# A change to a kernel

A Trainium2 kernel in raw Bass. Each change is traced through the code before it is run; then its result is given, and at the end why.

## The inputs

From the reference program:

~~~python
kernel_name = 'mk_flamingo_gated_d1_seqx_r2_6b4097'
~~~

The reference program's inputs, by name, type and shape:

~~~text
x: float32 [16, 224, 512]
ctx_768: float32 [16, 750, 384]
mask_BxS2_bk0: bool [16, 750]
g_xattn: float32 [1]
g_ffn: float32 [1]
L0_xattn_W_q: float32 [512, 512]
L0_xattn_W_k: float32 [384, 512]
L0_xattn_W_v: float32 [384, 512]
L0_xattn_W_o: float32 [512, 512]
L0_xattn_b_o: float32 [512]
L0_ffn_w1: float32 [2048, 512]
L0_ffn_b1: float32 [2048]
L0_ffn_w2: float32 [512, 2048]
L0_ffn_b2: float32 [512]
~~~

## The kernel

This version passes the check below. Parts that the changes do not touch are left out, as marked.

~~~python
from contextlib import ExitStack
import concourse.bass as bass
from concourse import mybir
from concourse.alu_op_type import AluOpType as ALU
ACT = mybir.ActivationFunctionType
AX = mybir.AxisListType
F32 = mybir.dt.float32
F16 = mybir.dt.float16
BF16 = mybir.dt.bfloat16
U8 = mybir.dt.uint8
NB = 16
TQ = 224
HT = TQ // 2
D = 512
KD = D // 128
J = 750
CH = J // 2
NT = 6
KT = J // NT
CD = 384
KC = CD // 128
H = 8
DH = 64
NP = H // 2
NU = 2 * H
F = 2048
KF = F // 128
NF = F // 512
PROBS = 4
WCH = 1024
NW = D * F // 128 // WCH
WS = 64.0
QSCALE = -(DH ** -0.5) / WS
BIG = 1e30
MAGIC = 12582912.0
QMAX = 127.0
EPS = 1e-5
CLIP = 1e-5
STAGE = {}
for _k in ("LC", "LX", "N1", "XN"):
    STAGE[_k] = 2
for _k in ("LM", "CX", "XT", "Q", "QL", "V", "K", "KL", "MB"):
    STAGE[_k] = 1
for _k in ("S", "E", "R", "T", "PV", "PL", "LR", "XB"):
    STAGE[_k] = 0
for _k in ("O", "L2", "L3", "L4", "XQ", "F1", "GE", "GS", "GM", "G2", "GI", "G3", "HT", "F2"):
    STAGE[_k] = -1
STAGE["WA"] = STAGE["WM"] = "weight means"
STAGE["WQ"] = "weight rounding"
STAGE_OF_ITEM = {("S", 0): 1, ("S", 1): 1, ("E", 0): 1, ("E", 1): 1, ("R", 0): 1, ("PV", NP - 1): -1,
                 ("PL", NP - 1): -1}
def stage(kind, n):
    return STAGE_OF_ITEM.get((kind, n), STAGE[kind])
SLOTS = [
    [("S", 2), ("R", 1), ("PV", 3), ("T", 0), ("LM", 0), ("CX", 0), ("XT", 0), ("E", 2), ("PL", 3), ("XT", 1),
     ("CX", 1)],
    [("S", 3), ("R", 2), ("T", 1), ("Q", 0), ("CX", 2), ("O", 0), ("E", 3), ("QL", 0), ("L2", 0)],
    [("S", 4), ("R", 3), ("T", 2), ("O", 1), ("LC", 0), ("L3", 0), ("E", 4), ("K", 0), ("L2", 1), ("KL", 0),
     ("L4", 0)],
    [("S", 5), ("R", 4), ("T", 3), ("K", 1), ("L3", 1), ("V", 0), ("E", 5), ("KL", 1), ("L4", 1), ("LX", 0)],
    [("S", 6), ("R", 5), ("XQ", 0), ("PV", 0), ("T", 4), ("F1", 0), ("E", 6), ("PL", 0), ("F1", 1), ("LR", 0)],
    [("S", 7), ("R", 6), ("T", 5), ("F1", 2), ("F1", 3), ("E", 7), ("GE", 0), ("V", 1)],
    [("S", 8), ("R", 7), ("T", 6), ("K", 2), ("XQ", 1), ("E", 8), ("KL", 2), ("GM", 0), ("Q", 1), ("QL", 1)],
    [("S", 9), ("R", 8), ("T", 7), ("V", 2), ("GS", 0), ("E", 9), ("K", 3), ("KL", 3), ("G2", 0)],
    [("S", 10), ("R", 9), ("PV", 1), ("T", 8), ("GI", 0), ("V", 3), ("E", 10), ("PL", 1)],
    [("S", 11), ("R", 10), ("T", 9), ("G3", 0), ("K", 4), ("F1", 4), ("E", 11), ("KL", 4), ("F1", 5)],
    [("S", 12), ("R", 11), ("T", 10), ("HT", 0), ("HT", 1), ("F1", 6), ("F1", 7), ("E", 12), ("GE", 1),
     ("V", 4), ("N1", 0)],
    [("S", 13), ("R", 12), ("T", 11), ("V", 5), ("E", 13), ("Q", 2), ("QL", 2), ("GM", 1)],
    [("S", 14), ("R", 13), ("PV", 2), ("T", 12), ("GS", 1), ("K", 5), ("E", 14), ("KL", 5), ("PL", 2),
     ("G2", 1), ("XN", 0)],
    [("S", 15), ("R", 14), ("T", 13), ("GI", 1), ("F2", 0), ("MB", 0), ("E", 15), ("XB", 0), ("XB", 1)],
    [("S", 0), ("R", 15), ("T", 14), ("G3", 1), ("K", 6), ("E", 0), ("Q", 3), ("KL", 6), ("QL", 3)],
    [("S", 1), ("R", 0), ("T", 15), ("HT", 2), ("HT", 3), ("K", 7), ("KL", 7), ("E", 1), ("F2", 1)],
]
ITEMS = []
for _n, _slot in enumerate(SLOTS):
    ITEMS += _slot + ([("WA", _n), ("WQ", _n)] if _n < 2 * NW else [])
ITEMS.append(("WM", 0))
GROUPS = [item for item in ITEMS if item[0] in ("O", "XT", "V", "XQ", "F1", "PV", "Q", "K", "HT", "F2")]
RING = 4
BANK = {item: n % RING for n, item in enumerate(GROUPS)}
PER_BATCH = {
    "scores": NU, "turned": 2 * NU, "weighted": NP, "k_proj": 2 * NP, "v_proj": NT, "x_turned": 2,
    "q_proj": NP, "o_proj": 2, "xq_turned": 2, "hidden": 2 * NF, "h_turned": 4, "ffn_out": 2,
    "row_min": NU, "recips": NU, "pt_even": NU, "k_lo": 2 * NP, "q_lo": NP, "xt_lo": 2, "attn_lo": NP,
# ... lines 87 to 93 left out
}
def groups_of(stages):
    return [g for g in GROUPS if stage(*g) in stages]
def last_user(group, stages, before):
    now = groups_of(stages)
    for g in reversed(now[:now.index(group)]):
        if BANK[g] == BANK[group]:
            return g, 0
    for g in reversed(groups_of(before)):
        if BANK[g] == BANK[group]:
            return g, -1
    return None, 0
READ_BY = {
    "O": lambda n: ("x2", n), "XT": lambda n: ("xt_lo", n), "V": lambda n: ("v_out", n),
    "XQ": lambda n: ("xq_t", n), "F1": lambda n: ("h_lin", n), "PV": lambda n: ("attn_lo", n),
    "Q": lambda n: ("q_lo", n), "K": lambda n: ("k_lo", n),
    "HT": lambda n: (("ht_even", "ht_odd")[n % 2], n // 2), "F2": lambda n: ("y", n),
}
FULL = (2, 1, 0, -1)
def stages_of(i):
    once = {-1: ("weight means",), 0: ("weight rounding",)}
    return tuple(s for s in FULL if 0 <= i + s < NB) + once.get(i, ())
LOOP_FROM, LOOP_TO = 2, NB - 2
def build(nc, x_d, ctx_d, mask_d, gx_d, gf_d, wq_d, wk_d, wv_d, wo_d, bo_d, w1_d, b1_d, w2_d, b2_d, out_d):
    with ExitStack() as stack:
        def sb(name, shape, dt):
            return stack.enter_context(nc.sbuf_tensor(name, shape, dt))
        def psum(name, shape, dt):
            return stack.enter_context(nc.psum_tensor(name, shape, dt))
        def sem(name):
            return stack.enter_context(nc.semaphore("s_" + name))
        ps_s = psum("ps_s", [128, 2, 512], F32)
        ps_t = psum("ps_t", [128, 2, 512], F32)
# ... lines 127 to 129 left out
        ones = sb("ones", [128, 128], F32)
        half_neg = sb("half_neg", [128, 2], F32)
        wq = sb("wq", [128, 2, KD, D], F16)
        wk = sb("wk", [128, 2, KC, D], F16)
        wv = sb("wv", [128, 2, KC, D], F16)
        wo = sb("wo", [128, 2, KD, D], F16)
        w1 = sb("w1", [128, KD * F], BF16)
        w2 = sb("w2", [128, KF * D], BF16)
# ... lines 138 to 140 left out
        gbo = sb("gbo", [HT, D], F32)
        gb2 = sb("gb2", [HT, D], F32)
        gate = sb("gate", [HT, 2], F32)
        tgate = sb("tgate", [HT, 2], F32)
        gx_ws = sb("gx_ws", [HT, 1], F32)
        wabs = sb("wabs", [128, 2 * NW], F32)
        wsum = sb("wsum", [128, 2], F32)
        wmean = sb("wmean", [128, 2], F32)
        wthr = sb("wthr", [128, 4], F32)
# ... lines 150 to 171 left out
        xr = sb("xr", [128, 2, 2, D], F32)
# ... lines 173 to 179 left out
        h_sb = sb("h_sb", [128, F], F32)
# ... lines 181 to 183 left out
        d_ctx, d_mask, d_x = sem("d_ctx"), sem("d_mask"), sem("d_x")
        d_k = [sem(f"d_k{n}") for n in range(NP)]
        d_q = [sem(f"d_q{n}") for n in range(NP)]
        d_res = [sem(f"d_res{n}") for n in range(2)]
        d_out = [sem(f"d_out{n}") for n in range(2)]
        d_w = [sem(f"d_w{n}") for n in range(4)]
        d_bias = sem("d_bias")
        d_chunk = [sem(f"d_chunk{n}") for n in range(2)]
        passed = sem("passed")
        consts = sem("consts")
        zeroed = sem("zeroed")
        whi = sem("whi")
        wready = sem("wready")
        gates = sem("gates")
        gscale = sem("gscale")
        gbias = sem("gbias")
        w_abs = sem("w_abs")
        w_sum = sem("w_sum")
        w_total = sem("w_total")
        w_mean = sem("w_mean")
        w_thr = sem("w_thr")
        w_neg = sem("w_neg")
        w_quant = sem("w_quant")
        def count(name, b, n):
            return b * PER_BATCH[name] + (n + 1)
        def need(eng, name, b, n):
            value = count(name, b, n)
            if not isinstance(value, int) or value > 0:
                eng.wait_ge(s[name], value)
        def need_dma(eng, sm, times, b, parity=None):
            value = (b + 1) * (16 * times) if parity is None else (b - parity) * (8 * times) + 16 * times
            if not isinstance(value, int) or value > 0:
                eng.wait_ge(sm, value)
        def settle(eng):
            eng.sem_inc(passed, 1)
        def need_bank(pe, item, i, stages, before):
            last, back = last_user(item, stages, before)
            if last is not None:
                name, n = READ_BY[last[0]](last[1])
                need(pe, name, i + back + stage(*last), n)
        def bodies(eng, emit):
            for i in range(-2, LOOP_FROM):
                emit(i, i % 2, stages_of(i), stages_of(i - 1))
            with eng.Fori(LOOP_FROM // 2, LOOP_TO // 2) as twice:
                emit(twice * 2, 0, FULL, FULL)
                emit(twice * 2 + 1, 1, FULL, FULL)
            for i in range(LOOP_TO, NB + 1):
                emit(i, i % 2, stages_of(i), stages_of(i - 1))
        stage_q = h_sb[:, :].rearrange("p (k n) -> p k n", k=KD)
        stage_k = xr[:, :, :, :].rearrange("p a b n -> p (a b) n")[:, 0:KC, :]
        stage_v = v_sb[:, 1, 0:KC, :]
        stage_o = pt[:, :, :, :].rearrange("p a t q -> p (a t q)")[:, 0:KD * D].rearrange("p (k n) -> p k n", k=KD)
        SPLITS = [(wk, stage_k), (wv, stage_v), (wq, stage_q), (wo, stage_o)]
        def chunk_stage(n):
            return h_sb[:, (n % 2) * WCH:(n % 2 + 1) * WCH]
        def chunk_of(w_1, w_2, n):
            return (w_1, w_2)[n // NW][:, (n % NW) * WCH:(n % NW + 1) * WCH]
        block = stack.enter_context(nc.Block())
        @block.sync
        def _(sp):
            for (_, staged), dram, landed in zip(SPLITS, (wk_d, wv_d, wq_d, wo_d), d_w):
                sp.dma_start(staged, dram[:, :, :]).then_inc(landed, 16)
            def emit(i, par, stages, before):
                for kind, n in ITEMS:
                    if stage(kind, n) not in stages:
                        continue
                    if kind in ("WA", "WQ"):
                        if kind == "WA":
                            if n == 0:
                                sp.wait_ge(wready, len(SPLITS))
                            if n >= 2:
                                sp.wait_ge(w_abs, n - 1)
                        elif n < 2:
                            sp.wait_ge(w_abs, 2 * NW - 1 + n)
                        else:
                            sp.wait_ge(w_quant, n - 1)
                        sp.dma_start(chunk_stage(n), chunk_of(w1_d, w2_d, n)).then_inc(d_chunk[n % 2], 16)
                        continue
                    if kind == "WM":
                        continue
                    b = i + stage(kind, n)
                    p = (par + stage(kind, n)) % 2
                    if kind == "LC":
                        need(sp, "ctx_lo", b - 1, KC - 1)
                        settle(sp)
# ... lines 269 to 272 left out
                        sp.dma_start(xa[:, :, :], x_d[b, :, :, :]).then_inc(d_x, 16)
                    elif kind == "LM":
                        need(sp, "mask_bias", b - 1, 0)
                        settle(sp)
                        sp.dma_start(mask[:, :], mask_d[b, :].partition_broadcast(HT)).then_inc(d_mask, 16)
                    elif kind == "LR":
                        need_dma(sp, d_out[p], 2, b - 2, p)
                        settle(sp)
                        sp.dma_start(xr[0:HT, p, :, :], x_d[b, :, :, :]).then_inc(d_res[p], 16)
                    elif kind == "QL":
                        need(sp, "q_lo", b, n)
                        settle(sp)
                        need(sp, "scores", b - 1, 4 * n + 3)
# ... lines 286 to 300 left out
                    elif kind == "F2":
                        need(sp, "y", b, n)
                        settle(sp)
                        sp.dma_start(out_d[b, :, n, :], xr[0:HT, p, n, :]).then_inc(d_out[p], 16)
                if i_is(i, -2):
                    sp.dma_start(gate[:, 0:1], gx_d[:].partition_broadcast(HT)).then_inc(d_bias, 16)
                    sp.dma_start(gate[:, 1:2], gf_d[:].partition_broadcast(HT)).then_inc(d_bias, 16)
                    sp.dma_start(gbo[:, :], bo_d[:].partition_broadcast(HT)).then_inc(d_bias, 16)
                    sp.dma_start(gb2[:, :], b2_d[:].partition_broadcast(HT)).then_inc(d_bias, 16)
                    sp.dma_start(b1[:, :], b1_d[:].partition_broadcast(HT)).then_inc(d_bias, 16)
            bodies(sp, emit)
            for p in range(2):
                sp.wait_ge(d_out[p], 32 * (NB // 2))
        @block.tensor
        def _(pe):
            pe.wait_ge(consts, 6)
            pe.wait_ge(wready, len(SPLITS))
            def split_product(out, terms, tiles):
                steps = [(t, a, c) for t in range(tiles) for a, c in ((0, 0), (1, 0), (0, 1))]
                for m, (t, a, c) in enumerate(steps):
                    lhs, rhs = terms(a, c, t)
                    mm = nc.tensor.matmul(out, lhs, rhs, start=(m == 0), stop=(m == len(steps) - 1))
                return mm
            def emit(i, par, stages, before):
                for kind, n in ITEMS:
                    if stage(kind, n) not in stages:
                        continue
                    if kind == "WM":
                        pe.wait_ge(w_sum, 1)
                        nc.tensor.matmul(ps_t[:, 0, 0:2], ones[:, :], wsum[:, :], start=True,
                                         stop=True).then_inc(w_total, 1)
                        continue
                    if kind in ("WA", "WQ"):
                        continue
                    b = i + stage(kind, n)
                    p = (par + stage(kind, n)) % 2
                    g = ps_g[BANK[kind, n]] if (kind, n) in BANK else None
                    if g is not None:
                        need_bank(pe, (kind, n), i, stages, before)
                    if kind == "S":
                        h, half = n // 2, n % 2
                        if half == 0 and h % 2 == 0:
                            need_dma(pe, d_q[h // 2], 4, b)
                            need_dma(pe, d_k[h // 2], 4, b)
                        need(pe, "row_min", b, n - 1)
                        for c in range(2):
                            for part in range(2):
                                mm = nc.tensor.matmul(ps_s[0:HT, c, 0:CH],
                                                      q_st[:, h, part, half * HT:(half + 1) * HT],
                                                      k_st[:, h, c * CH:(c + 1) * CH],
                                                      start=(part == 0), stop=(part == 1))
                        mm.then_inc(s["scores"], 1)
                    elif kind == "T":
                        need(pe, "probs", b, n)
                        if n == 0 and i_is(i, 0):
                            pe.wait_ge(w_mean, 1)
                        for c in range(2):
                            need(pe, ("pt_even", "pt_odd")[c], b, n - 1)
                            for t in range(NT // 2):
                                key = (c * (NT // 2) + t) * KT
                                mm = nc.tensor.transpose(ps_t[0:KT, c, t * HT:(t + 1) * HT],
                                                         prob[:, n % PROBS, key:key + KT], ident[0:HT, 0:HT])
                            mm.then_inc(s["turned"], 1)
# ... lines 364 to 390 left out
                    elif kind == "V":
                        need(pe, "ctx_lo", b, KC - 1)
                        split_product(g[0:KT, :], lambda a, c, k: (ctx[:, a, k, n * KT:(n + 1) * KT],
                                                                   wv[:, c, k, :]), KC).then_inc(s["v_proj"], 1)
                    elif kind == "O":
                        need(pe, "attn_lo", b, NP - 1)
                        split_product(g[0:HT, :], lambda a, c, k: (attn[:, a, k, n * HT:(n + 1) * HT],
                                                                   wo[:, c, k, :]), NP).then_inc(s["o_proj"], 1)
                    elif kind == "XQ":
                        need(pe, "xq", b, n)
# ... lines 401 to 405 left out
                    elif kind == "F1":
                        half, f = n // NF, n % NF
                        need(pe, "xq_t", b, half)
                        if n == 0 and i_is(i, 1):
                            pe.wait_ge(w_quant, 2 * NW)
                        for k in range(KD):
                            mm = nc.tensor.matmul(g[0:HT, :], xqt[:, k, :], w1v[:, k, f * 512:(f + 1) * 512],
# ... lines 413 to 423 left out
                    elif kind == "F2":
# ... lines 425 to 428 left out
                                                  start=(k == 0), stop=(k == KF - 1))
                        mm.then_inc(s["ffn_out"], 1)
            bodies(pe, emit)
        @block.vector
        def _(dve):
            dve.memset(half_neg[:, :], -0.5).then_inc(consts, 1)
            for m, (w, staged) in enumerate(SPLITS):
                dve.wait_ge(whi, m + 1)
                nc.vector.scalar_tensor_tensor(out=w[:, 1, :, :], in0=staged, scalar=WS, in1=w[:, 0, :, :],
                                               op0=ALU.mult, op1=ALU.subtract).then_inc(wready, 1)
            dve.wait_ge(gates, 1)
            nc.vector.tensor_scalar(gx_ws[:, :], tgate[:, 0:1], 1.0 / WS, None, ALU.mult).then_inc(gscale, 1)
            nc.vector.tensor_scalar(gbo[:, :], gbo[:, :], tgate[:, 0:1], None, ALU.mult).then_inc(gbias, 1)
            nc.vector.tensor_scalar(gb2[:, :], gb2[:, :], tgate[:, 1:2], None, ALU.mult).then_inc(gbias, 1)
            def emit(i, par, stages, before):
                for kind, n in ITEMS:
                    if stage(kind, n) not in stages:
                        continue
                    if kind == "WM":
                        dve.wait_ge(w_abs, 2 * NW)
                        nc.vector.tensor_reduce(wsum[:, :], wabs[:, :].rearrange("p (a c) -> p a c", a=2), AX.X,
                                                ALU.add).then_inc(w_sum, 1)
                        dve.wait_ge(w_total, 1)
                        nc.vector.tensor_scalar(wmean[:, :], ps_t[:, 0, 0:2], 1.0 / (D * F), CLIP, ALU.mult,
                                                ALU.max).then_inc(w_mean, 1)
                        dve.wait_ge(w_mean, 1)
                        nc.vector.tensor_scalar(wthr[:, 0:2], wmean[:, :], 0.5, None, ALU.mult).then_inc(w_thr, 1)
                        nc.vector.tensor_scalar(wthr[:, 2:4], wmean[:, :], -0.5, None, ALU.mult).then_inc(w_thr, 1)
                        nc.vector.tensor_tensor(gw2[:, :], wmean[0:HT, 1:2], tgate[:, 1:2], ALU.mult)\
                            .then_inc(w_thr, 1)
                        continue
                    if kind == "WQ":
                        m = n // NW
                        dve.wait_ge(d_chunk[n % 2], 16 * (NW + n // 2 + 1))
                        dve.wait_ge(w_thr, 3)
                        if n >= 2:
                            dve.wait_ge(w_quant, n - 1)
                        below = hq[:, (n % 2) * WCH:(n % 2 + 1) * WCH]
                        nc.vector.tensor_scalar(below, chunk_stage(n), wthr[:, 2 + m:3 + m], None,
                                                ALU.is_lt).then_inc(w_neg, 1)
                        dve.wait_ge(w_neg, n + 1)
                        nc.vector.scalar_tensor_tensor(out=chunk_of(w1, w2, n), in0=chunk_stage(n),
                                                       scalar=wthr[:, m:m + 1], in1=below, op0=ALU.is_gt,
                                                       op1=ALU.subtract).then_inc(w_quant, 1)
                        continue
                    if kind == "WA":
                        continue
                    b = i + stage(kind, n)
                    p = (par + stage(kind, n)) % 2
                    g = ps_g[BANK[kind[0] + {"QL": "", "KL": "", "PL": "V"}[kind], n]] \
# ... lines 479 to 491 left out
                    elif kind == "T":
# ... lines 493 to 495 left out
                        nc.vector.tensor_copy(pt[0:KT, h % 2, 0:NT // 2, half * HT:(half + 1) * HT],
                                              ps_t[0:KT, 0, 0:NT // 2 * HT].rearrange("p (t q) -> p t q", q=HT))\
                            .then_inc(s["pt_even"], 1)
                    elif kind == "PL":
                        need(dve, "attn_hi", b, n)
                        nc.vector.tensor_tensor(attn[:, 1, n, :], g[:, 0:TQ], attn[:, 0, n, :], ALU.subtract)\
                            .then_inc(s["attn_lo"], 1)
                    elif kind == "KL":
                        need(dve, "k_hi", b, n)
                        c = n % 2
                        nc.vector.scalar_tensor_tensor(out=k_nat[:, 1, c * CH:(c + 1) * CH], in0=g[:, 0:CH],
                                                       scalar=1.0 / WS, in1=k_nat[:, 0, c * CH:(c + 1) * CH],
                                                       op0=ALU.mult, op1=ALU.subtract).then_inc(s["k_lo"], 1)
                    elif kind == "QL":
                        need(dve, "q_hi", b, n)
# ... lines 511 to 535 left out
                    elif kind == "O":
                        if n == 0 and i_is(i, 1):
                            dve.wait_ge(gscale, 1)
                        need(dve, "o_proj", b, n)
                        need(dve, "x_res", b, n)
# ... lines 541 to 543 left out
                    elif kind == "L2":
                        need(dve, "x2", b, n)
                        need(dve, "x2_mean", b - 1, n)
                        nc.vector.bn_stats(st2[:, n, :], xr[0:HT, p, n, :]).then_inc(s["x2_stats"], 1)
                        need(dve, "x2_stats", b, n)
                        settle(dve)
# ... lines 550 to 554 left out
                        nc.vector.tensor_reduce(sm2[:, n, 2:3], xc[:, n, :], AX.X, ALU.max,
                                                apply_absolute_value=True).then_inc(s["x2_max"], 1)
                    elif kind == "L3":
                        need(dve, "x2_rstd", b, n)
# ... lines 559 to 562 left out
                        nc.vector.tensor_scalar(sm2[:, n, 4:5], sm2[:, n, 3:4], 1.0 / QMAX, wmean[0:HT, 0:1],
                                                ALU.mult, ALU.mult).then_inc(s["x2_scale"], 1)
                        nc.vector.reciprocal(sm2[:, n, 5:6], sm2[:, n, 3:4]).then_inc(s["x2_rec"], 1)
                        need(dve, "x2_rec", b, n)
                        nc.vector.tensor_scalar(sm2[:, n, 6:7], sm2[:, n, 5:6], sm2[:, n, 1:2], QMAX, ALU.mult,
                                                ALU.mult).then_inc(s["x2_mult"], 1)
                    elif kind == "L4":
                        need(dve, "x2_mult", b, n)
# ... lines 571 to 580 left out
                    elif kind == "F1":
# ... lines 582 to 585 left out
                        nc.vector.scalar_tensor_tensor(out=h_sb[0:HT, f * 512:(f + 1) * 512], in0=g[0:HT, :],
                                                       scalar=sm2[:, half, 4:5], in1=b1[:, f * 512:(f + 1) * 512],
                                                       op0=ALU.mult, op1=ALU.add).then_inc(s["h_lin"], 1)
                    elif kind == "GM":
                        need(dve, "gelu", b, n)
                        nc.vector.tensor_reduce(smh[:, n, 2:3], h_sb[0:HT, :], AX.X, ALU.max,
                                                apply_absolute_value=True).then_inc(s["h_max"], 1)
                    elif kind == "G2":
                        need(dve, "h_rms", b, n)
# ... lines 595 to 598 left out
                        nc.vector.tensor_scalar(smh[:, n, 4:5], smh[:, n, 3:4], 1.0 / QMAX, gw2[:, 0:1],
                                                ALU.mult, ALU.mult).then_inc(s["h_scale"], 1)
                        nc.vector.reciprocal(smh[:, n, 5:6], smh[:, n, 3:4]).then_inc(s["h_rec"], 1)
                        need(dve, "h_rec", b, n)
                        nc.vector.tensor_scalar(smh[:, n, 6:7], smh[:, n, 5:6], smh[:, n, 1:2], QMAX, ALU.mult,
                                                ALU.mult).then_inc(s["h_mult"], 1)
                    elif kind == "G3":
                        need(dve, "h_int", b, n)
# ... lines 607 to 614 left out
                    elif kind == "F2":
                        need(dve, "ffn_out", b, n)
                        need(dve, "x2_res", b, n)
                        need(dve, "h_scale", b, n)
                        nc.vector.scalar_tensor_tensor(out=xr[0:HT, p, n, :], in0=g[0:HT, :],
                                                       scalar=smh[:, n, 4:5], in1=xr[0:HT, p, n, :], op0=ALU.mult,
                                                       op1=ALU.add).then_inc(s["y"], 1)
            bodies(dve, emit)
        @block.scalar
        def _(act):
            for m, (w, staged) in enumerate(SPLITS):
                act.wait_ge(d_w[m], 16)
                nc.scalar.activation(w[:, 0, :, :], staged, ACT.Copy, scale=WS).then_inc(whi, 1)
            act.wait_ge(d_bias, 80)
            nc.scalar.activation(tgate[:, :], gate[:, :], ACT.Tanh).then_inc(gates, 1)
            def emit(i, par, stages, before):
                for kind, n in ITEMS:
                    if stage(kind, n) not in stages:
                        continue
                    if kind == "WA":
                        act.wait_ge(d_chunk[n % 2], 16 * (n // 2 + 1))
                        if n >= 2:
                            act.wait_ge(w_abs, n - 1)
                        nc.scalar.activation(hq[:, (n % 2) * WCH:(n % 2 + 1) * WCH], chunk_stage(n), ACT.Abs,
                                             accum_out=wabs[:, n:n + 1]).then_inc(w_abs, 1)
                        continue
                    if kind in ("WQ", "WM"):
                        continue
                    b = i + stage(kind, n)
                    p = (par + stage(kind, n)) % 2
                    g = ps_g[BANK[kind, n]] if (kind, n) in BANK else None
                    if kind == "E":
                        need(act, "row_min", b, n)
                        nc.scalar.activation(prob[:, n % PROBS, :], prob[:, n % PROBS, :], ACT.Exp, bias=rmin[:, n:n + 1],
                                             scale=-1.0, accum_out=rsum[:, n:n + 1]).then_inc(s["expd"], 1)
                    elif kind == "T":
                        need(act, "turned", b, 2 * n + 1)
                        need(act, "weighted", b, n // 4 - 1)
                        h, half = n // 2, n % 2
                        nc.scalar.activation(pt[0:KT, h % 2, NT // 2:NT, half * HT:(half + 1) * HT],
                                             ps_t[0:KT, 1, 0:NT // 2 * HT].rearrange("p (t q) -> p t q", q=HT),
                                             ACT.Copy).then_inc(s["pt_odd"], 1)
                    elif kind == "PV":
                        need(act, "weighted", b, n)
                        need(act, "o_proj", b - 1, 1)
                        nc.scalar.activation(attn[:, 0, n, :], g[:, 0:TQ], ACT.Copy).then_inc(s["attn_hi"], 1)
                    elif kind == "K":
                        j, c = n // 2, n % 2
# ... lines 663 to 667 left out
                        nc.scalar.activation(k_nat[:, 0, c * CH:(c + 1) * CH], g[:, 0:CH], ACT.Copy,
                                             scale=1.0 / WS).then_inc(s["k_hi"], 1)
                    elif kind == "Q":
                        need(act, "q_proj", b, n)
# ... lines 672 to 689 left out
                    elif kind == "CX":
                        need_dma(act, d_ctx, 1, b)
                        need(act, "k_proj", b - 1, 2 * NP - 1)
                        need(act, "v_proj", b - 1, NT - 1)
                        nc.scalar.activation(ctx[:, 0, n, :], ctx_f[:, n, :], ACT.Copy).then_inc(s["ctx_hi"], 1)
                    elif kind == "GE":
                        need(act, "h_lin", b, NF * n + NF - 1)
                        nc.scalar.activation(h_sb[0:HT, :], h_sb[0:HT, :], ACT.Gelu).then_inc(s["gelu"], 1)
                    elif kind == "GS":
                        need(act, "gelu", b, n)
# ... lines 700 to 710 left out
        def _(pool):
            nc.gpsimd.memset(ones[:, :], 1.0).then_inc(consts, 1)
            for m in (ident, ident_h):
                nc.gpsimd.memset(m[:, :], 0.0).then_inc(consts, 1)
            pool.wait_ge(consts, 4)
            for m in (ident, ident_h):
                nc.gpsimd.affine_select(out=m[:, :], in_=m[:, :], compare_op=ALU.not_equal, fill=1.0, base=0,
                                        pattern=[[-1, 128]], channel_multiplier=1).then_inc(consts, 1)
            def emit(i, par, stages, before):
                for kind, n in ITEMS:
                    if stage(kind, n) not in stages or kind in ("WA", "WM", "WQ"):
                        continue
                    b = i + stage(kind, n)
                    p = (par + stage(kind, n)) % 2
                    if kind == "R":
                        need(pool, "recips", b, n)
                        settle(pool)
                        nc.gpsimd.tensor_scalar(prob[:, n % PROBS, :], prob[:, n % PROBS, :], rrec[:, n:n + 1], 1.0,
                                                ALU.mult, ALU.mult).then_inc(s["probs"], 1)
                    elif kind == "CX":
                        need(pool, "ctx_hi", b, n)
# ... lines 732 to 748 left out
                    elif kind == "XB":
                        if n == 0:
                            need_dma(pool, d_res[p], 1, b, p)
                            if i_is(i, 0):
                                pool.wait_ge(gbias, 2)
                        nc.gpsimd.tensor_tensor(xr[0:HT, p, n, :], xr[0:HT, p, n, :], gbo[:, :], ALU.add)\
                            .then_inc(s["x_res"], 1)
# ... lines 756 to 780 left out
            bodies(pool, emit)
def i_is(i, value):
    return isinstance(i, int) and i == value
def kernel(**inputs):
# ... lines 785 to 787 left out
    def rows(w, tiles):
        w = np.asarray(w)
        return np.ascontiguousarray(w.reshape(tiles, 128, w.shape[1]).transpose(1, 0, 2))
# ... lines 791 to 809 left out
    args = [nc.dram_tensor(f"in_{k}", a.shape, mybir.dt.from_np(a.dtype), kind="ExternalInput").ap()
            for k, a in arrays.items()]
    out = nc.dram_tensor("out", (NB, HT, 2, D), F32, kind="ExternalOutput").ap()
# ... lines 813 to 817 left out
~~~

## The check

Each version is built for the chip and then run in the instruction-level simulator with its race detector on. The run must end, and the outputs must be finite and agree with the reference within bounds. A version can fail by a data race, a semaphore race, a deadlock, NaN or inf, wrong values, a read of memory that it has not written, or a refusal by the build. The simulator fills memory that was never written with NaN and refuses most reads of bytes that still belong to an earlier tile.

## Change 1, to the kernel above

~~~diff
--- before.py
+++ after.py
@@ -29,6 +29,7 @@
 PROBS = 4
 WCH = 1024
 NW = D * F // 128 // WCH
+STAGES = 3
 WS = 64.0
 QSCALE = -(DH ** -0.5) / WS
 BIG = 1e30
@@ -45,8 +46,9 @@
     STAGE[_k] = 0
 for _k in ("O", "L2", "L3", "L4", "XQ", "F1", "GE", "GS", "GM", "G2", "GI", "G3", "HT", "F2"):
     STAGE[_k] = -1
-STAGE["WA"] = STAGE["WM"] = "weight means"
-STAGE["WQ"] = "weight rounding"
+STAGE["PW"] = "projection weights"
+STAGE["WA"] = "weight sums"
+STAGE["WG"] = STAGE["WM"] = STAGE["WQ"] = "weight rounding"
 STAGE_OF_ITEM = {("S", 0): 1, ("S", 1): 1, ("E", 0): 1, ("E", 1): 1, ("R", 0): 1, ("PV", NP - 1): -1,
                  ("PL", NP - 1): -1}
 def stage(kind, n):
@@ -54,29 +56,32 @@
 SLOTS = [
     [("S", 2), ("R", 1), ("PV", 3), ("T", 0), ("LM", 0), ("CX", 0), ("XT", 0), ("E", 2), ("PL", 3), ("XT", 1),
      ("CX", 1)],
-    [("S", 3), ("R", 2), ("T", 1), ("Q", 0), ("CX", 2), ("O", 0), ("E", 3), ("QL", 0), ("L2", 0)],
+    [("S", 3), ("R", 2), ("T", 1), ("Q", 0), ("CX", 2), ("O", 0), ("LX", 0), ("PW", 0), ("E", 3), ("QL", 0),
+     ("L2", 0)],
     [("S", 4), ("R", 3), ("T", 2), ("O", 1), ("LC", 0), ("L3", 0), ("E", 4), ("K", 0), ("L2", 1), ("KL", 0),
-     ("L4", 0)],
-    [("S", 5), ("R", 4), ("T", 3), ("K", 1), ("L3", 1), ("V", 0), ("E", 5), ("KL", 1), ("L4", 1), ("LX", 0)],
+     ("L4", 0), ("PW", 1)],
+    [("S", 5), ("R", 4), ("T", 3), ("K", 1), ("L3", 1), ("V", 0), ("E", 5), ("KL", 1), ("L4", 1)],
     [("S", 6), ("R", 5), ("XQ", 0), ("PV", 0), ("T", 4), ("F1", 0), ("E", 6), ("PL", 0), ("F1", 1), ("LR", 0)],
-    [("S", 7), ("R", 6), ("T", 5), ("F1", 2), ("F1", 3), ("E", 7), ("GE", 0), ("V", 1)],
-    [("S", 8), ("R", 7), ("T", 6), ("K", 2), ("XQ", 1), ("E", 8), ("KL", 2), ("GM", 0), ("Q", 1), ("QL", 1)],
+    [("S", 7), ("R", 6), ("T", 5), ("F1", 2), ("F1", 3), ("E", 7), ("GE", 0), ("V", 1), ("N1", 0)],
+    [("S", 8), ("R", 7), ("T", 6), ("K", 2), ("XQ", 1), ("E", 8), ("KL", 2), ("GM", 0), ("Q", 1), ("QL", 1),
+     ("XN", 0), ("PW", 2), ("PW", 3)],
     [("S", 9), ("R", 8), ("T", 7), ("V", 2), ("GS", 0), ("E", 9), ("K", 3), ("KL", 3), ("G2", 0)],
     [("S", 10), ("R", 9), ("PV", 1), ("T", 8), ("GI", 0), ("V", 3), ("E", 10), ("PL", 1)],
     [("S", 11), ("R", 10), ("T", 9), ("G3", 0), ("K", 4), ("F1", 4), ("E", 11), ("KL", 4), ("F1", 5)],
     [("S", 12), ("R", 11), ("T", 10), ("HT", 0), ("HT", 1), ("F1", 6), ("F1", 7), ("E", 12), ("GE", 1),
-     ("V", 4), ("N1", 0)],
+     ("V", 4)],
     [("S", 13), ("R", 12), ("T", 11), ("V", 5), ("E", 13), ("Q", 2), ("QL", 2), ("GM", 1)],
     [("S", 14), ("R", 13), ("PV", 2), ("T", 12), ("GS", 1), ("K", 5), ("E", 14), ("KL", 5), ("PL", 2),
-     ("G2", 1), ("XN", 0)],
+     ("G2", 1)],
     [("S", 15), ("R", 14), ("T", 13), ("GI", 1), ("F2", 0), ("MB", 0), ("E", 15), ("XB", 0), ("XB", 1)],
     [("S", 0), ("R", 15), ("T", 14), ("G3", 1), ("K", 6), ("E", 0), ("Q", 3), ("KL", 6), ("QL", 3)],
     [("S", 1), ("R", 0), ("T", 15), ("HT", 2), ("HT", 3), ("K", 7), ("KL", 7), ("E", 1), ("F2", 1)],
 ]
 ITEMS = []
 for _n, _slot in enumerate(SLOTS):
-    ITEMS += _slot + ([("WA", _n), ("WQ", _n)] if _n < 2 * NW else [])
-ITEMS.append(("WM", 0))
+    ITEMS += _slot + [("WA", _n)]
+    ITEMS += [("WG", 0)] if _n == 0 else [("WM", 0)] if _n == 1 else [("WQ", _n - 2)] if _n < 14 else \
+        [("WQ", 2 * _n - 16), ("WQ", 2 * _n - 15)]
 GROUPS = [item for item in ITEMS if item[0] in ("O", "XT", "V", "XQ", "F1", "PV", "Q", "K", "HT", "F2")]
 RING = 4
 BANK = {item: n % RING for n, item in enumerate(GROUPS)}
@@ -111,7 +116,7 @@
 }
 FULL = (2, 1, 0, -1)
 def stages_of(i):
-    once = {-1: ("weight means",), 0: ("weight rounding",)}
+    once = {-2: ("projection weights",), -1: ("weight sums",), 0: ("weight rounding",)}
     return tuple(s for s in FULL if 0 <= i + s < NB) + once.get(i, ())
 LOOP_FROM, LOOP_TO = 2, NB - 2
 def build(nc, x_d, ctx_d, mask_d, gx_d, gf_d, wq_d, wk_d, wv_d, wo_d, bo_d, w1_d, b1_d, w2_d, b2_d, out_d):
@@ -188,7 +193,7 @@
         d_out = [sem(f"d_out{n}") for n in range(2)]
         d_w = [sem(f"d_w{n}") for n in range(4)]
         d_bias = sem("d_bias")
-        d_chunk = [sem(f"d_chunk{n}") for n in range(2)]
+        d_chunk = [sem(f"d_chunk{n}") for n in range(STAGES)]
         passed = sem("passed")
         consts = sem("consts")
         zeroed = sem("zeroed")
@@ -233,33 +238,48 @@
         stage_k = xr[:, :, :, :].rearrange("p a b n -> p (a b) n")[:, 0:KC, :]
         stage_v = v_sb[:, 1, 0:KC, :]
         stage_o = pt[:, :, :, :].rearrange("p a t q -> p (a t q)")[:, 0:KD * D].rearrange("p (k n) -> p k n", k=KD)
-        SPLITS = [(wk, stage_k), (wv, stage_v), (wq, stage_q), (wo, stage_o)]
+        SPLITS = [(wq, stage_q, wq_d), (wk, stage_k, wk_d), (wv, stage_v, wv_d), (wo, stage_o, wo_d)]
+        USES_W = {"Q": 1, "K": 2, "V": 3, "O": 4}
         def chunk_stage(n):
-            return h_sb[:, (n % 2) * WCH:(n % 2 + 1) * WCH]
+            if n % STAGES < 2:
+                return h_sb[:, (n % STAGES) * WCH:(n % STAGES + 1) * WCH]
+            return xr[:, 1, :, :].rearrange("p a n -> p (a n)")
         def chunk_of(w_1, w_2, n):
             return (w_1, w_2)[n // NW][:, (n % NW) * WCH:(n % NW + 1) * WCH]
         block = stack.enter_context(nc.Block())
         @block.sync
         def _(sp):
-            for (_, staged), dram, landed in zip(SPLITS, (wk_d, wv_d, wq_d, wo_d), d_w):
-                sp.dma_start(staged, dram[:, :, :]).then_inc(landed, 16)
             def emit(i, par, stages, before):
                 for kind, n in ITEMS:
                     if stage(kind, n) not in stages:
                         continue
+                    if kind == "PW":
+                        _, staged, dram = SPLITS[n]
+                        sp.dma_start(staged, dram[:, :, :]).then_inc(d_w[n], 16)
+                        continue
                     if kind in ("WA", "WQ"):
-                        if kind == "WA":
-                            if n == 0:
-                                sp.wait_ge(wready, len(SPLITS))
-                            if n >= 2:
-                                sp.wait_ge(w_abs, n - 1)
-                        elif n < 2:
-                            sp.wait_ge(w_abs, 2 * NW - 1 + n)
-                        else:
-                            sp.wait_ge(w_quant, n - 1)
-                        sp.dma_start(chunk_stage(n), chunk_of(w1_d, w2_d, n)).then_inc(d_chunk[n % 2], 16)
-                        continue
-                    if kind == "WM":
+                        first = 0 if n == 0 and kind == "WA" else n + STAGES - 1
+                        for m in range(first, n + STAGES):
+                            if kind == "WA" and m == 0:
+                                sp.wait_ge(wready, 2)
+                            if kind == "WA" and m >= 2 * NW:
+                                sp.wait_ge(w_abs, m - STAGES + 1)
+                                sp.dma_start(chunk_stage(m), chunk_of(w1_d, w2_d, m - 2 * NW))\
+                                    .then_inc(d_chunk[m % STAGES], 16)
+                            elif kind == "WA":
+                                if m >= STAGES:
+                                    sp.wait_ge(w_abs, m - STAGES + 1)
+                                sp.dma_start(chunk_stage(m), chunk_of(w1_d, w2_d, m))\
+                                    .then_inc(d_chunk[m % STAGES], 16)
+                            elif m < 2 * NW:
+                                if m == STAGES - 1:
+                                    sp.wait_ge(w_abs, 2 * NW)
+                                else:
+                                    sp.wait_ge(w_quant, m - STAGES + 1)
+                                sp.dma_start(chunk_stage(m + 2 * NW), chunk_of(w1_d, w2_d, m))\
+                                    .then_inc(d_chunk[(m + 2 * NW) % STAGES], 16)
+                        continue
+                    if kind in ("WM", "WG"):
                         continue
                     b = i + stage(kind, n)
                     p = (par + stage(kind, n)) % 2
@@ -276,6 +296,8 @@
                         settle(sp)
                         sp.dma_start(mask[:, :], mask_d[b, :].partition_broadcast(HT)).then_inc(d_mask, 16)
                     elif kind == "LR":
+                        if i_is(i, 1):
+                            sp.wait_ge(w_quant, 2 * NW)
                         need_dma(sp, d_out[p], 2, b - 2, p)
                         settle(sp)
                         sp.dma_start(xr[0:HT, p, :, :], x_d[b, :, :, :]).then_inc(d_res[p], 16)
@@ -314,7 +336,6 @@
         @block.tensor
         def _(pe):
             pe.wait_ge(consts, 6)
-            pe.wait_ge(wready, len(SPLITS))
             def split_product(out, terms, tiles):
                 steps = [(t, a, c) for t in range(tiles) for a, c in ((0, 0), (1, 0), (0, 1))]
                 for m, (t, a, c) in enumerate(steps):
@@ -327,14 +348,17 @@
                         continue
                     if kind == "WM":
                         pe.wait_ge(w_sum, 1)
+                        need(pe, "pt_even", 0, 1)
                         nc.tensor.matmul(ps_t[:, 0, 0:2], ones[:, :], wsum[:, :], start=True,
                                          stop=True).then_inc(w_total, 1)
                         continue
-                    if kind in ("WA", "WQ"):
+                    if kind in ("PW", "WA", "WG", "WQ"):
                         continue
                     b = i + stage(kind, n)
                     p = (par + stage(kind, n)) % 2
                     g = ps_g[BANK[kind, n]] if (kind, n) in BANK else None
+                    if n == 0 and kind in USES_W and i_is(b, 0):
+                        pe.wait_ge(wready, USES_W[kind])
                     if g is not None:
                         need_bank(pe, (kind, n), i, stages, before)
                     if kind == "S":
@@ -352,7 +376,7 @@
                         mm.then_inc(s["scores"], 1)
                     elif kind == "T":
                         need(pe, "probs", b, n)
-                        if n == 0 and i_is(i, 0):
+                        if n == 2 and i_is(i, 0):
                             pe.wait_ge(w_mean, 1)
                         for c in range(2):
                             need(pe, ("pt_even", "pt_odd")[c], b, n - 1)
@@ -432,17 +456,24 @@
         @block.vector
         def _(dve):
             dve.memset(half_neg[:, :], -0.5).then_inc(consts, 1)
-            for m, (w, staged) in enumerate(SPLITS):
-                dve.wait_ge(whi, m + 1)
-                nc.vector.scalar_tensor_tensor(out=w[:, 1, :, :], in0=staged, scalar=WS, in1=w[:, 0, :, :],
-                                               op0=ALU.mult, op1=ALU.subtract).then_inc(wready, 1)
-            dve.wait_ge(gates, 1)
-            nc.vector.tensor_scalar(gx_ws[:, :], tgate[:, 0:1], 1.0 / WS, None, ALU.mult).then_inc(gscale, 1)
-            nc.vector.tensor_scalar(gbo[:, :], gbo[:, :], tgate[:, 0:1], None, ALU.mult).then_inc(gbias, 1)
-            nc.vector.tensor_scalar(gb2[:, :], gb2[:, :], tgate[:, 1:2], None, ALU.mult).then_inc(gbias, 1)
             def emit(i, par, stages, before):
                 for kind, n in ITEMS:
                     if stage(kind, n) not in stages:
+                        continue
+                    if kind == "PW":
+                        w, staged, _ = SPLITS[n]
+                        dve.wait_ge(whi, n + 1)
+                        nc.vector.scalar_tensor_tensor(out=w[:, 1, :, :], in0=staged, scalar=WS, in1=w[:, 0, :, :],
+                                                       op0=ALU.mult, op1=ALU.subtract).then_inc(wready, 1)
+                        continue
+                    if kind == "WG":
+                        dve.wait_ge(gates, 1)
+                        nc.vector.tensor_scalar(gx_ws[:, :], tgate[:, 0:1], 1.0 / WS, None, ALU.mult)\
+                            .then_inc(gscale, 1)
+                        nc.vector.tensor_scalar(gbo[:, :], gbo[:, :], tgate[:, 0:1], None, ALU.mult)\
+                            .then_inc(gbias, 1)
+                        nc.vector.tensor_scalar(gb2[:, :], gb2[:, :], tgate[:, 1:2], None, ALU.mult)\
+                            .then_inc(gbias, 1)
                         continue
                     if kind == "WM":
                         dve.wait_ge(w_abs, 2 * NW)
@@ -459,15 +490,16 @@
                         continue
                     if kind == "WQ":
                         m = n // NW
-                        dve.wait_ge(d_chunk[n % 2], 16 * (NW + n // 2 + 1))
+                        at = n + 2 * NW
+                        dve.wait_ge(d_chunk[at % STAGES], 16 * (at // STAGES + 1))
                         dve.wait_ge(w_thr, 3)
                         if n >= 2:
                             dve.wait_ge(w_quant, n - 1)
                         below = hq[:, (n % 2) * WCH:(n % 2 + 1) * WCH]
-                        nc.vector.tensor_scalar(below, chunk_stage(n), wthr[:, 2 + m:3 + m], None,
+                        nc.vector.tensor_scalar(below, chunk_stage(at), wthr[:, 2 + m:3 + m], None,
                                                 ALU.is_lt).then_inc(w_neg, 1)
                         dve.wait_ge(w_neg, n + 1)
-                        nc.vector.scalar_tensor_tensor(out=chunk_of(w1, w2, n), in0=chunk_stage(n),
+                        nc.vector.scalar_tensor_tensor(out=chunk_of(w1, w2, n), in0=chunk_stage(at),
                                                        scalar=wthr[:, m:m + 1], in1=below, op0=ALU.is_gt,
                                                        op1=ALU.subtract).then_inc(w_quant, 1)
                         continue
@@ -622,17 +654,21 @@
             bodies(dve, emit)
         @block.scalar
         def _(act):
-            for m, (w, staged) in enumerate(SPLITS):
-                act.wait_ge(d_w[m], 16)
-                nc.scalar.activation(w[:, 0, :, :], staged, ACT.Copy, scale=WS).then_inc(whi, 1)
-            act.wait_ge(d_bias, 80)
-            nc.scalar.activation(tgate[:, :], gate[:, :], ACT.Tanh).then_inc(gates, 1)
             def emit(i, par, stages, before):
                 for kind, n in ITEMS:
                     if stage(kind, n) not in stages:
                         continue
+                    if kind == "PW":
+                        w, staged, _ = SPLITS[n]
+                        act.wait_ge(d_w[n], 16)
+                        nc.scalar.activation(w[:, 0, :, :], staged, ACT.Copy, scale=WS).then_inc(whi, 1)
+                        continue
+                    if kind == "WG":
+                        act.wait_ge(d_bias, 80)
+                        nc.scalar.activation(tgate[:, :], gate[:, :], ACT.Tanh).then_inc(gates, 1)
+                        continue
                     if kind == "WA":
-                        act.wait_ge(d_chunk[n % 2], 16 * (n // 2 + 1))
+                        act.wait_ge(d_chunk[n % STAGES], 16 * (n // STAGES + 1))
                         if n >= 2:
                             act.wait_ge(w_abs, n - 1)
                         nc.scalar.activation(hq[:, (n % 2) * WCH:(n % 2 + 1) * WCH], chunk_stage(n), ACT.Abs,
@@ -718,7 +754,7 @@
                                         pattern=[[-1, 128]], channel_multiplier=1).then_inc(consts, 1)
             def emit(i, par, stages, before):
                 for kind, n in ITEMS:
-                    if stage(kind, n) not in stages or kind in ("WA", "WM", "WQ"):
+                    if stage(kind, n) not in stages or kind in ("PW", "WA", "WG", "WM", "WQ"):
                         continue
                     b = i + stage(kind, n)
                     p = (par + stage(kind, n)) % 2
~~~

### Trace

1. The hunks, in diff order.
- `STAGES = 3`: three chunk buffers in place of two.
- `STAGE` table: `PW` in "projection weights", `WA` in "weight sums", and `WG`, `WM`, `WQ` in "weight rounding".
- `SLOTS`: `LX 0` moves to slot 1, `N1 0` to slot 5, `XN 0` to slot 6; `PW` 0 to 3 land in slots 1, 2, 6, 6.
- `ITEMS`: `WA` n at every slot end, then `WG` (slot 0), `WM` (slot 1), `WQ` 0..11 (slots 2..13), `WQ` 12..15 (slots 14, 15).
- `stages_of`: projection weights at i=-2, sums at -1, rounding at 0.
- `d_chunk` has three semaphores; the third chunk buffer is `xr[:, 1]`; `SPLITS` order is q, k, v, o.
- sync: DMA prologue replaced; `LR` gains a wait at i=1.
- tensor: the wait on all of `wready` goes and per-kind waits come; `WM` waits on `pt_even`; the `w_mean` wait moves from `T` 0 to `T` 2.
- vector, scalar, pool: prologues move into `PW` and `WG`.

2. Sizes. NW = 512·2048/128/1024 = 8, so 2·NW = 16 chunks and 16 slots. `WQ` at slot 14 gives 12, 13 and at slot 15 gives 14, 15, so all sixteen appear. `xr[:, 1]` holds 2·512 = 1024 F32, equal to `WCH`, over 128 partitions. `h_sb` is 2048 F32, two chunks. Shapes agree.

3. Load counting on sync. `WA` 0 issues m = 0, 1, 2; `WA` n then issues m = n+2. `WA` 14 issues m = 16 and `WA` 15 issues m = 17, both in the `m >= 2 * NW` branch, reading w1 chunks 0 and 1. `WQ` 0 runs `range(2, 3)`: m = 2 is `STAGES - 1`, waits `w_abs >= 16`, loads position 18. `WQ` 13 gives m = 15, position 31; 14 and 15 issue nothing. Positions 0..31 are each loaded once, in order.

4. Reuse of a chunk buffer. For position m the wait is `w_abs >= m - 2`, that is `WA` m-3 done: the previous holder. Position 16 waits 14 (`WA` 13), position 17 waits 15 (`WA` 14). Position 18 waits 16. Position m+16 in rounding (m=3, position 19) held position 16, that is `WQ` 0, and the wait is `w_quant >= 1`. Match. `WQ` reads position `at`, wait 16·(at//3 + 1): at=16 gives 96 on `d_chunk[1]`, the sixth load there (1,4,7,10,13,16). Exact. Each load on a semaphore is issued after the consumer saw the previous one finish, so no two share one in flight.

5. Does sync stall itself? In i=-1, after `WA` n, sync waits for `w_abs` n, which ACT has to reach: `WA` n-1 lies in an earlier slot. In i=0, `WQ` n waits `w_quant >= n`, produced by the previous `WQ`. `WQ` 0 follows `WM`. No later item is required of the other engines by these waits, apart from their own progress.

6. First users of the weights. `PW` items belong to i=-2, with stages (2,) there: batch 0 items at stage 2, namely `LC`, `LX`, `N1`, `XN`. In item order at i=-2, the loads apart: `PW` 0 (slot 1), `PW` 1 (slot 2), `N1` (slot 5), `XN` (slot 6), `PW` 2, `PW` 3. Sync: `LX`, `PW` 0, `LC`, `PW` 1, later 2 and 3. Sync waits there: `LC` needs `ctx_lo` of batch -1, count 0 or below, skipped. No stall.

7. Staging aliases. `stage_q` is `h_sb`, 4·512 = 2048. `stage_k` is `xr` tiles 0..2, covering `xr[:, 0]` and half of `xr[:, 1]`. `stage_v` is `v_sb[:, 1, 0:KC]`; `stage_o` is `pt`. Chunk positions 0, 1 overwrite `h_sb` and position 2 overwrites `xr[:, 1]`. The wait is `wready >= 2`: `PW` 0 and 1 by DVE are done, and those are q and k in the new order. DVE increments follow its in-order stream and `whi` covers ACT's read before it. Closed for both.

8. `stage_v` in `v_sb[:, 1]`: who overwrites it? Item `V` at stage 1, slot 3 on, first for batch 1 at i=0. PE `V` 0 of batch 0 waits `wready >= 3`, and evacuation waits for `v_proj`. So v's split is done before any write of `v_sb`, provided USES_W applies: `n == 0 and kind in USES_W and i_is(b, 0)`; `V` 0 at i=-1 gives b = 0. Is the semaphore `zeroed` an issue? Only its declaration is printed.

9. `stage_o` in `pt`, first written by `T` of batch 0 at i=0. ACT and DVE in program order have passed `PW` 3 in i=-2. ACT's `pt_odd` copy follows ACT's `whi`, but DVE `PW` 3 also reads `stage_o`. Is ACT's write ordered after that DVE read? ACT waits `turned` 2n+1; PE `T` 0 waits `probs`, behind `R`, `recips` and `scores`, whose inputs come from q, k evacuations by DVE (`q_lo`, `k_lo`), later in DVE's stream than `PW` 3. Closed through `QL` and `KL` of i=-1.

10. Is `wready` 4 needed by `O` only at i=1, stage -1: b = 0, i=1, an int, wait 4. Q 0 at i=-1 waits 1; K 0 waits 2. `Q` 0 is in slot 1, before `K` 0. Later Q, K n have the wait behind them in PE order. `wready` only rises by DVE in order. Fine.

11. `xr[:, 1]` between i=-1 and i=0. It is used by chunk positions 2, 5, …, 29 (29 is rounding chunk 13). `LR` stage 0 writes `xr[0:HT, p]`: b=0 gives p=0 at i=0. That lies over `stage_k`'s first part, read before `wready` 2, which sync waited for. At i=1, b=1, p=1: the added wait `w_quant >= 16`. `LR` sits in slot 4 of i=1; all `WQ` are emitted in i=0, so DVE reaches them. `XB` at i=0 touches `xr[:, 0]`. `L2` and `F2` at i=1, b=0, touch p=0. No overlap. `h_sb` is first written by `F1` at i=1, on DVE, after DVE's own `WQ`s in order, with `need h_lin` style semaphores; PE `F1` 0 waits `w_quant >= 16`, and the DVE write waits on its output. Closed.

12. Bias. `WG` at i=0, slot 0, on ACT waits `d_bias >= 80`. Sync issues those five DMAs at the end of i=-2. DVE `WG` follows; gbo scaled, pool waits `gbias` 2 at `XB`, i=0, slot 13. `gw2` in `WM` reads `tgate[:, 1:2]`, after DVE waited `gates`. `gx_ws` is awaited at `O`, i=1. Closed.

13. `WM` at i=0, slot 1, after `T` 0 and `T` 1 in `ITEMS`. `T` 1 is inside slot 1's list, and `WM` follows. PE writes `ps_t[:, 0, 0:2]`, bank 0 of `ps_t`; it waits `pt_even` of batch 0, n=1: count(0, 1) = 2. That is DVE's read of bank 0 after `T` 1, the only reader of half 0 (ACT reads half 1). `pt_even` is incremented per `T`, 16 per batch. DVE's own order: `T` 0, `T` 1, then `WM`. PE waits `w_sum`, DVE's `WM` waits `w_abs >= 16`, all of i=-1. DVE then waits `w_total`. PE goes on to `T` 2, which waits `w_mean >= 1` before writing bank 0. `T` 2 is slot 2, after `WM`. The DVE read of `ps_t` precedes that. Closed.

14. A cycle at `WM`? PE waits `pt_even` 2: needs DVE at `T` 1, needs PE's `T` 1 and `probs` 1, from `R` 1 in slot 0 on Pool; E 1 comes from stage 1 at i=-1. Nothing behind `WM` on PE is needed. In PE order `Q`, `O` in slot 1 come before; DVE handles `QL` 0 before `WM`. Fine.

15. `hq` is the scratch of `WA` (ACT) and `below` (DVE). `WQ` 0 is behind `w_thr`, behind `w_abs` 16. DVE `WQ` n reuses half n%2 behind `w_quant >= n - 1`. `hq`'s regular writers are in `GS` and `G3` at stage -1, i=1 on. They are after `F1`, hence after `w_quant` 16. Closed.

16. Moved items `LX` (slot 1), `N1` (slot 5), `XN` (slot 6), all stage 2. `XT` (stage 1) at slot 0 of the next iteration reads the result of `XN`, so `XN` precedes it. But `XN` for b+1 now writes the normalised x earlier in the iteration: `XT` 0, 1 of b are both in slot 0, before slot 6. The transposed x is consumed by `Q` from another buffer. `LX` in slot 1 overwrites `xa`, last read for the previous batch by `XT` 0 and 1, in slot 0 of the same iteration. Its waiting lines are left out (269 to 272). A semaphore cycle would need `LX` to wait on later work; `XT` 0 and 1 stand in slot 0, before it. Could a hidden `need` in `XN` hold an index tied to `XT`? `XT` precedes it in every stream now as before.

17. Bank ring. `GROUPS` takes only listed kinds; `LX`, `N1`, `XN`, `PW` are absent, so `BANK` and `last_user` are unchanged.

18. Semaphore race candidates: `wready`, `whi`, `w_abs` each have one incrementing engine. `d_bias` counts five DMAs to the total 80. `d_chunk` has one load in flight each. `w_thr` total 3. All waits are at totals or ordered counts. `d_w[n]` has one DMA each.

19. DVE read-after-write in `WG`: `gbo` scaling reads `tgate`, produced by ACT behind `gates`. `gx_ws` is awaited by `gscale`. `gb2`'s use, on pool, awaits `gbias` 2 before the first `XB`, itself in pool order.

20. Leftover NaN questions: partitions 112..127 of `xr[:, 1]` and `h_sb` are filled by the chunk loads before being read. `ones` and `wsum` are covered by `consts` 6 and `w_sum`.

21. Does sync block `LM` or loads at i=-1? `WA` 0 in slot 0 waits `wready` 2, after `LM` 0. DVE has `PW` 0, 1 in i=-2, behind whatever `N1` needs from `LX` only. With sync already past `LX` there is no loop. At i=0, sync's `WQ` 0 waits `w_abs` 16 (done by then), and `WQ` 1 in slot 3 waits `w_quant` 1, which needs `w_thr`, `WM`, `T` 1, `probs` 1: their DMA (`QL`, `KL` copies of batch 0) were issued in i=-1. DVE `WQ` 0 sits in slot 2 after `KL` 0 of batch 1, whose supplies need `ctx` of batch 1: `LC` of b=1 was issued at i=-1. Closed.

22. Weighing. No printed line shows a fault. The riskiest new access is the third chunk buffer in `xr[:, 1]`, closed by `sp.wait_ge(wready, 2)` in front and `sp.wait_ge(w_quant, 2 * NW)` at `LR` behind. The next is the matmul of `WM` into a live `ps_t` bank, closed by `need(pe, "pt_even", 0, 1)` and the `w_mean` wait at `T` 2. What remains open is in the unprinted `LX`, `N1`, `XN` lines. The forecast is a pass.

Verdict before the run: it passes the check (chance of passing: 80 in 100).

### Result

The version passed the check.

## Why change 1 passed

A near version failed with a data race:

~~~text
PsumBankConflict: PSUM bank conflict (core 0): DVE READ(ps_t) and the earlier PE WRITE(ps_t) both use PSUM bank 2, partitions 0-31, and nothing orders them: the earlier instruction is PE instruction #238 and engine DVE is only synchronized with PE instructions through #231.
Prior Instruction I-1056 :  PE Matmult out=[dt.float32@ps_t_set+224:[[1024, 125], [1, 112]]] in=[dt.float32@ident_set:[[128, 112], [1, 112]], dt.float32@prob_set+1750:[[3000, 112], [1, 125]]] start_tensor_calc=True stop_tensor_calc=True is_transpose=True tile_size=(128, 128) tile_position=(0, 0)  update:S[s_turned]++1
[cut]
~~~

From that version to this one:

~~~diff
--- before.py
+++ after.py
@@ -241,5 +241,4 @@
         SPLITS = [(wq, stage_q, wq_d), (wk, stage_k, wk_d), (wv, stage_v, wv_d), (wo, stage_o, wo_d)]
         USES_W = {"Q": 1, "K": 2, "V": 3, "O": 4}
-        SUMS = NT // 2 * HT
         def chunk_stage(n):
             if n % STAGES < 2:
@@ -350,5 +349,6 @@
                     if kind == "WM":
                         pe.wait_ge(w_sum, 1)
-                        nc.tensor.matmul(ps_t[:, 0, SUMS:SUMS + 2], ones[:, :], wsum[:, :], start=True,
+                        need(pe, "pt_even", 0, 1)
+                        nc.tensor.matmul(ps_t[:, 0, 0:2], ones[:, :], wsum[:, :], start=True,
                                          stop=True).then_inc(w_total, 1)
                         continue
@@ -377,4 +377,6 @@
                     elif kind == "T":
                         need(pe, "probs", b, n)
+                        if n == 2 and i_is(i, 0):
+                            pe.wait_ge(w_mean, 1)
                         for c in range(2):
                             need(pe, ("pt_even", "pt_odd")[c], b, n - 1)
@@ -479,5 +481,5 @@
                                                 ALU.add).then_inc(w_sum, 1)
                         dve.wait_ge(w_total, 1)
-                        nc.vector.tensor_scalar(wmean[:, :], ps_t[:, 0, SUMS:SUMS + 2], 1.0 / (D * F), CLIP, ALU.mult,
+                        nc.vector.tensor_scalar(wmean[:, :], ps_t[:, 0, 0:2], 1.0 / (D * F), CLIP, ALU.mult,
                                                 ALU.max).then_inc(w_mean, 1)
                         dve.wait_ge(w_mean, 1)
~~~

The weakest place is `WM`, now set between `T` 1 and `T` 2 of batch 0. Its matmul and its DVE read use `ps_t[:, 0, 0:2]`, in the bank that every even-half transpose writes. Before its transposes `T` 2 now has `if n == 2 and i_is(i, 0): pe.wait_ge(w_mean, 1)`, and `w_mean` is raised by the `tensor_scalar` that reads those sums.

The near version lacked that wait and put the sums at columns `SUMS:SUMS + 2`. Its message names a transpose with `prob_set+1750`, which is 2·750 + 250, and `ps_t_set+224`, which is 2·112: the third transpose of `T` 2, half 0. DVE was synchronized through PE #231. From `WM`'s matmul, `S` 4 adds four matmuls and `T` 2 three transposes, which gives #238, so #231 is that matmul and the DVE read is very likely `WM`'s. `ps_s` fills two banks first, so PSUM bank 2 is `ps_t` half 0.

The deciding rule is in the message and in the Trainium skill (PSUM): two engines on one bank and quadrant must be ordered, even at disjoint columns. Separate columns were therefore no protection. Before the change, `WM` stood at the end of i = -1 and the same wait stood at `T` 0.

`need(pe, "pt_even", 0, 1)` orders the other side; its absence with columns 0:2 was not run.

On a chip. No chip run of this version is shown, and a pass in the simulator leaves that open.

The trace in hindsight. The forecast was right. Step 13 decided it: DVE reads half 0 in `WM` before `T` 2 may write, by `w_mean`.

Step 14, "`Q`, `O` in slot 1 come before": at i = 0 no `O` is emitted, since stage -1 would be batch -1. Step 21, "behind whatever `N1` needs from `LX` only": `PW` 0 and 1 stand in slots 1 and 2, ahead of `N1` in slot 5. Step 1, "vector, scalar, pool: prologues move into `PW` and `WG`", is false for pool: its hunk only adds `PW` and `WG` to the kinds that it skips, and its prologue stays. None of these changes the result.

Steps 6, 15, 16 and 19 lean on left-out lines (the engines of `N1` and `XN`, the writers of `hq`, the waits of `LX`, the use of `gb2`); step 8 left `zeroed` open. The pass settles these doubts for the simulator.

To carry over. When a small matmul is moved between other users of a PSUM bank, check that the next PE write to that bank waits for the read of its result; separate columns of the bank do not replace that wait.
